# A change to a kernel

A Trainium2 kernel in raw Bass. Each change is traced through the code before it is run; then its result is given, and at the end why.

## The inputs

The reference program's inputs, by name, type and shape:

~~~text
L0_attn_X: float32 [8, 512, 128]
L0_attn_W_in: float32 [128, 4096]
L0_attn_b_in: float32 [4096]
L0_attn_W_out: float32 [1024, 128]
L0_attn_b_out: float32 [128]
L0_ffn_W1: float32 [8, 128, 512]
L0_ffn_b1: float32 [8, 512]
L0_ffn_W2: float32 [8, 512, 128]
L0_ffn_b2: float32 [8, 128]
L0_ffn_Wr: float32 [128, 8]
L0_ffn_br: float32 [8]
L1_attn_W_q: float32 [128, 128]
L1_attn_b_q: float32 [128]
L1_attn_W_k: float32 [128, 128]
L1_attn_b_k: float32 [128]
L1_attn_W_v: float32 [128, 128]
L1_attn_b_v: float32 [128]
L1_attn_W_o: float32 [128, 128]
L1_attn_b_o: float32 [128]
L1_ffn_w_router: float32 [128]
L1_ffn_w_block: float32 [128, 128]
~~~

## The kernel

This version passes the check below. Parts that the changes do not touch are left out, as marked.

~~~python
from contextlib import ExitStack
import numpy as np
import concourse.bass as bass
from concourse import mybir
ALU = mybir.AluOpType
ACT = mybir.ActivationFunctionType
AX = mybir.AxisListType
F32 = mybir.dt.float32
F32R = mybir.dt.float32r
P = 128
B, T, D = 8, 512, 128
NC = T // P
H0, E0 = 16, 64
PAIRS = H0 // 2
QUADS = H0 // 4
ATT_EPS = 1e-4
LN_EPS = 1e-5
NE, FF = 8, 512
NF = FF // P
# ... lines 20 to 23 left out
NQ = B * QUADS
HR = 6
def build(nc, a, out):
# ... lines 27 to 31 left out
    rwd = scratch("routing", (2, NE, T))
    with ExitStack() as ctx:
        def both(name, shape):
            return ctx.enter_context(nc.sbuf_tensor(name, shape, F32))
        ident = both("ident", [P, P])
# ... lines 37 to 48 left out
def product(nc, out, lhsT, rhs, start=True, stop=True):
    for i, (u, v) in enumerate(((0, 0), (1, 0), (0, 1))):
        m = nc.tensor.matmul(out, lhsT[u], rhs[v], start=start and i == 0, stop=stop and i == 2)
    return m
def fill(nc, bank, ident, n):
    for i in range(n):
        nc.tensor.matmul(bank[:, i % NC * P:(i % NC + 1) * P], ident[:, :], ident[:, :], start=True, stop=True)
def build_attention(nc, ctx, a, ident, x1, dsum, drec):
    with ExitStack() as own:
        def sb(name, shape, dt=F32):
            return own.enter_context(nc.sbuf_tensor(name, shape, dt))
        def psum(name, shape):
            return own.enter_context(nc.psum_tensor(name, shape, F32))
        def sem(name):
            return ctx.enter_context(nc.semaphore(name))
# ... lines 64 to 77 stand in the diff
        row_one = sb("row_one", [P, 2, 2])
        row_any = sb("row_any", [P, 2, 2])
# ... lines 80 to 83 left out
        mv = sb("mv", [P, NC, 2])
        std = sb("std", [P, NC])
# ... lines 86 to 97 stand in the diff
        ssum = sb("ssum", [P, 4 * T // P])
        srec = sb("srec", [P, 4 * T // P])
        oT = sb("oT", [P, T])
        xc = sb("xc", [P, NC, D])
        sc = psum("sc", [P, 2, 2, T])
        pj = psum("pj", [P, 3, T])
# ... lines 104 to 110 left out
        s_late_in = sem("s_late_in")
# ... lines 112 to 120 left out
        s_xs = sem("s_xs")
        s_pj = sem("s_pj")
# ... lines 123 to 126 left out
        s_sc = sem("s_sc")
        s_d2 = sem("s_d2")
# ... lines 129 to 135 left out
        s_sum_in = sem("s_sum_in")
        s_rec = sem("s_rec")
# ... lines 138 to 147 stand in the diff
            return range(8) if b == 0 else range(4, 8)
        def bank_uses(j, k):
            names = []
            b, q = divmod(j, QUADS)
            if j + 1 < NQ:
                names += [("p", j + 1, i) for i in (((Q0, K0), (Q1, K1), (G0, G1), ())[k])]
            if k == 0 and 0 <= j - 2 < NQ:
# ... lines 155 to 163 stand in the diff
            if k == 2 and j + 1 < NQ:
                names += [("q2", j + 1), ("k2", j + 1)]
# ... lines 166 to 168 left out
        use = {("turn", 0, 0): 0, ("turn", 0, 1): 1}
        for j in PERIODS:
            for k in range(SLOTS):
                for name in bank_uses(j, k):
                    use[name] = len(use)
# ... lines 174 to 181 left out
        def sync(sp):
            X = a["X"].rearrange("(b c p) d -> b p c d", c=NC, p=P)
            def load_x(tile, b, sem):
                sp.dma_start(tile[:, :, :], X[b]).then_inc(sem, 16)
            load_x(xa, 0, s_xa)
            sp.dma_start(ident[:, :], a["c_ident"]).then_inc(s_ident, 16)
            n = PAIRS * 3 * P
            staged = w[:, 1].rearrange("p u c t -> p (u c t)")
            W = a["W_qkg"].rearrange("p g i e -> p (g i e)")
            sp.dma_start(staged[:, 0:n // QUADS], W[:, 0:n // QUADS]).then_inc(s_w_in, 16)
            sp.dma_start(bqkg[:, :, :], a["b_qkg"]).then_inc(s_in, 16)
# ... lines 193 to 199 stand in the diff
            load_x(xa, 1, s_xa)
            def normalizer(j):
                q = j % QUADS
                sp.wait_ge(s_pj_free, use["sum", j] + 1)
                sp.dma_start(dsum[q], srow[0:P:32, :]).then_inc(s_sum_out, 16)
                sp.wait_ge(s_sum_out, 16 * (j + 1))
                sp.dma_start(ssum[:, :], dsum[q].rearrange("u t -> (u t)").rearrange("(p k) -> p k", p=P)).then_inc(s_sum_in, 16)
# ... lines 207 to 212 stand in the diff
            def store_x1(b):
                sp.wait_ge(s_pj_free, use["out_t", b] + 1)
                sp.dma_start(x1[b], xc[:, :, :]).then_inc(s_x1_out, 16)
                sp.wait_ge(s_x1_out, 16 * (b + 1))
# ... lines 217 to 229 stand in the diff
            pool.wait_ge(s_ones, 2)
            for v in range(2):
                nc.gpsimd.memset(head[64 * v:64 * v + 64, v, :], 1.0).then_inc(s_ones, 1)
            source, hi, lo = weights_to_split()[0]
            pool.wait_ge(s_ones, 4)
            pool.wait_ge(s_wsplit, 1)
            nc.gpsimd.tensor_tensor(lo, source, hi.bitcast(F32), ALU.subtract).then_inc(s_wsplit, 1)
            def squares(j, r):
                g = 2 * j + r
                pool.wait_ge(s_pj_free, use["p", j, 3 * r] + 1)
                if j >= 1:
                    pool.wait_ge(s_pj, use["q2", j - 1] + 1)
                nc.gpsimd.tensor_tensor(sqq[:, r, :], query[:, g % 3, :], query[:, g % 3, :], ALU.mult).then_inc(s_sq, 1)
                pool.wait_ge(s_pj_free, use["p", j, 3 * r + 1] + 1)
                if j >= 1:
                    pool.wait_ge(s_pj, use["k2", j - 1] + 1)
                nc.gpsimd.tensor_tensor(sqk[:, r, :], key[:, g % 3, :], key[:, g % 3, :], ALU.mult).then_inc(s_sq, 1)
            def add_chunks(j, u):
                n = 3 * (4 * j + u)
                pool.wait_ge(s_w, 4 * j + u + 1)
                if j >= 1:
                    pool.wait_ge(s_pj, use["sum", j - 1] + 1)
# ... lines 252 to 255 left out
            def normalize(j):
                q = j % QUADS
                pool.wait_ge(s_bc, 32 * (j + 1))
# ... lines 259 to 279 stand in the diff
                if n >= 3:
                    pe.wait_ge(s_pj_free, n - 2)
                return n % 3
            def turn(b):
                pe.wait_ge(s_xn, NC * (b + 1))
                for h in range(2):
                    n = bank(("turn", b, h))
                    for c in range(2 * h, 2 * h + 2):
                        m = nc.tensor.transpose(pj[:, n, c % 2 * P:(c % 2 + 1) * P], xa[:, c, :], ident[:, :])
                    m.then_inc(s_pj, 1)
            def values(b, n):
# ... lines 291 to 297 stand in the diff
                if q == 0 and i == Q0:
                    pe.wait_ge(s_pj_free, use["turn", b, 1] + 1)
# ... lines 300 to 306 stand in the diff
                    fill(nc, pj[:, n, :], ident, 5)
                pe.wait_ge(s_sq, 4 * j + 4)
                for u in range(4):
                    m = nc.tensor.matmul(pj[32 * u:32 * u + 32, n, :], head[:, u // 2, :], squares[:, u % 2, :],
                                         start=True, stop=True)
                m.then_inc(s_pj, 1)
            def distances(j, k):
# ... lines 314 to 316 left out
                if k == 2:
                    pe.wait_ge(s_pj_free, use["k2", j] + 1)
                halves = [slice(64 * v, 64 * v + 64) for v in range(2)]
                for i in range(2):
                    c = 2 * k % NC + i
# ... lines 322 to 328 stand in the diff
                    for v in range(2):
                        m = nc.tensor.matmul(sc[:, i, v, :], key[halves[v], g % 3, c * P:(c + 1) * P],
                                             query[halves[v], g % 3, :], start=False, stop=True)
                    m.then_inc(s_sc, 1)
            def weighted_values(j, r):
                g = 2 * (j % QUADS) + r
                pe.wait_ge(s_w, 4 * j + 2 * r + 2)
                if j % QUADS == 0 and r == 0:
                    pe.wait_ge(s_pj_free, use["v", j // QUADS, 7] + 1)
# ... lines 338 to 344 left out
            def sums(j):
# ... lines 346 to 349 left out
                for u in range(4):
                    m = nc.tensor.matmul(pj[32 * u:32 * u + 32, n, :], ones[:, :], wsum[:, u, :], start=True, stop=True)
                m.then_inc(s_pj, 1)
            def last_sums():
                n = bank(("sum", NQ - 1))
                pe.wait_ge(s_w, 4 * NQ)
                for c in range(NC):
                    for u in range(4):
                        m = nc.tensor.matmul(pj[32 * u:32 * u + 32, n, :], ones[:, :], w[:, (NQ - 1) % 2, u, c, :],
                                             start=(c == 0), stop=(c == NC - 1))
                m.then_inc(s_pj, 1)
# ... lines 361 to 373 stand in the diff
                pe.wait_ge(s_pj_free, use["out", QUADS * b + QUADS - 1] + 1)
                for c in range(NC):
                    m = nc.tensor.transpose(pj[:, n, c * P:(c + 1) * P], oT[:, c * P:(c + 1) * P], ident[:, :])
                m.then_inc(s_pj, 1)
            def step(j, k):
                b, q = divmod(j, QUADS)
# ... lines 380 to 386 left out
                if k == 0 and 0 <= j - 2 < NQ:
                    sums(j - 2)
# ... lines 389 to 398 stand in the diff
                    squared_lengths(j + 1, "q2", sqq)
# ... lines 400 to 405 stand in the diff
            pe.wait_ge(s_ident, 16)
            fill(nc, pj[:, use["turn", 0, 0], :], ident, 6)
            turn(0)
            fill(nc, pj[:, use["turn", 0, 1] + 1, :], ident, 5)
# ... lines 410 to 415 left out
        def vector(dve):
            def bank(name):
                n = use[name]
                dve.wait_ge(s_pj, n + 1)
                return n % 3
# ... lines 421 to 424 left out
                layernorm_apply(nc, dve, xa, 0, xa, mv, std[:, :], rstd[:, :], b, s_std, s_rstd, s_xn)
            def turned(b):
# ... lines 427 to 435 stand in the diff
                if b == 0 and n == 0:
                    dve.wait_ge(s_late_in, 16 * N_LATE)
                cols = slice(h * T, (h + 1) * T)
                nc.vector.tensor_tensor(vt[:, c, cols], pj[:, bank(("v", b, n)), :], bv[:, cols], ALU.add).then_inc(s_pj_free, 1)
            def projection(j, i):
                q = j % QUADS
                r, part = divmod(i, 3)
                s = (2 * j + r) % 3
                source, bias = pj[:, bank(("p", j, i)), :], bqkg[:, 2 * q + r, part:part + 1]
                if part == 0:
                    nc.vector.tensor_scalar(query[:, s, :], source, bias, -2.0, ALU.add, ALU.mult).then_inc(s_pj_free, 1)
                elif part == 1:
                    nc.vector.tensor_scalar(key[:, s, :], source, bias, None, ALU.add).then_inc(s_pj_free, 1)
                else:
                    if j >= QUADS:
                        dve.wait_ge(s_hT, j - QUADS + 1)
                    nc.vector.tensor_scalar(gT[:, 2 * q + r, :], source, bias, None, ALU.add).then_inc(s_pj_free, 1)
            def row_factors():
# ... lines 454 to 457 left out
                nc.vector.tensor_tensor(row_one[:, :, :], row[:, :, 0:4:2], row[:, :, 1:4:2], ALU.subtract).then_inc(s_row, 1)
                nc.vector.tensor_tensor(row_any[:, :, :], row[:, :, 0:4:2], row[:, :, 1:4:2], ALU.add).then_inc(s_row, 1)
                nc.vector.tensor_tensor(row_low[:, :], row[:, 0, 1:2], row[:, 1, 1:2], ALU.add).then_inc(s_row, 1)
# ... lines 461 to 467 left out
            def high_rows(source, factor, one):
                nc.vector.tensor_scalar(high[:, :], source, factor, one, ALU.mult, ALU.add).then_inc(s_high, 1)
            def query_rows(j):
                if j >= 1:
                    dve.wait_ge(s_pj_free, use["k2", j - 1] + 1)
                source = pj[:, bank(("q2", j)), :]
# ... lines 474 to 477 left out
                nc.vector.scalar_tensor_tensor(qrow[:, j % 2, :], source, row_low[:, 0:1], high[:, :].bitcast(F32),
                                               ALU.mult, ALU.subtract).then_inc(s_pj_free, 1)
            def key_rows(j):
                dve.wait_ge(s_pj_free, use["q2", j] + 1)
                source = pj[:, bank(("k2", j)), :]
                for r in range(2):
                    if r == 1:
# ... lines 485 to 491 stand in the diff
                if j >= 2:
                    dve.wait_ge(s_added, 12 * (j - 2) + 6 * r + 6)
                for i in range(2):
                    c = 2 * k % NC + i
                    dve.wait_ge(s_sc, 8 * j + 2 * k + i + 1)
                    nc.vector.tensor_scalar(w[:, s, 2 * r:2 * r + 2, c, :], sc[:, i, :, :], 0.0, None,
                                            ALU.max).then_inc(s_d2, 1)
            def weighted_values(j, r):
                g = 2 * (j % QUADS) + r
                dve.wait_ge(s_av, 2 * j + r + 1)
                dve.wait_ge(s_pj_free, use["p", j, 3 * r + 2] + 1)
                nc.vector.tensor_tensor(gT[:, g, :], av[:, :], gT[:, g, :], ALU.mult).then_inc(s_gated, 1)
            def sums(j):
                if j >= 1:
                    dve.wait_ge(s_sum_out, 16 * j)
                nc.vector.tensor_scalar(srow[:, :], pj[:, bank(("sum", j)), :], ATT_EPS, None, ALU.add).then_inc(s_pj_free, 1)
            def reciprocals(j):
                dve.wait_ge(s_sum_in, 16 * (j + 1))
                nc.vector.reciprocal(srec[:, :], ssum[:, :]).then_inc(s_rec, 1)
            def output(j):
                n = bank(("out", j))
                if j % QUADS == 0:
                    nc.vector.tensor_scalar(oT[:, :], pj[:, n, :], bout[:, 0:1], None, ALU.add).then_inc(s_pj_free, 1)
                else:
                    dve.wait_ge(s_pj_free, use["out", j - 1] + 1)
                    nc.vector.tensor_tensor(oT[:, :], oT[:, :], pj[:, n, :], ALU.add).then_inc(s_pj_free, 1)
            def add_output(b):
                n = bank(("out_t", b))
                dve.wait_ge(s_xc, 16 * (b + 1))
                nc.vector.tensor_tensor(xc[:, :, :], xc[:, :, :], pj[:, n, :].rearrange("p (c d) -> p c d", c=NC),
                                        ALU.add).then_inc(s_pj_free, 1)
            def step(j, k):
# ... lines 524 to 537 left out
                if k == 1 and q == 1 and b < B:
                    for n in later_values(b):
# ... lines 540 to 549 stand in the diff
                    turned(b + 1)
                if k == 2 and j + 1 < NQ:
# ... lines 552 to 557 stand in the diff
            norm_stats(0)
# ... lines 559 to 562 left out
            for j in range(-1, NQ - 1):
                for k in range(SLOTS):
# ... lines 565 to 573 stand in the diff
                act.wait_ge(s_sqrt, j * 4 + u + 1)
# ... lines 575 to 578 left out
            def weights(j):
                b, q = divmod(j, QUADS)
# ... lines 581 to 592 left out
            nc.scalar.copy(first_hi, first).then_inc(s_wsplit, 1)
            act.wait_ge(s_rest_in, 16)
            nc.scalar.copy(second_hi, second).then_inc(s_rest_h, 1)
            act.wait_ge(s_wv_in, 16)
            nc.scalar.copy(values_hi, values).then_inc(s_rest_h, 1)
            nc.scalar.copy(rest_hi, rest).then_inc(s_rest_h, 1)
            act.wait_ge(s_pj_free, use["p", 0, Q1] + 1)
            nc.scalar.activation(sqq[:, 1, :], query[:, 1, :], ACT.Square).then_inc(s_sq, 1)
# ... lines 601 to 606 stand in the diff
        return sync, gpsimd, tensor, vector, scalar, signals
# ... lines 608 to 615 left out
def layernorm_apply(nc, dve, x, b, xn, mv, std, rstd, n, s_std, s_rstd, s_xn):
# ... lines 617 to 619 left out
    for c in range(NC):
        nc.vector.tensor_scalar(xn[:, c, :], chunk(x, b, c), mv[:, c, 0:1], rstd[:, c:c + 1],
                                ALU.subtract, ALU.mult).then_inc(s_xn, 1)
# ... lines 623 to 627 left out
def build_rest(nc, ctx, a, ident, front, x1, rwd, out, first):
    att_sync, att_gpsimd, att_tensor, att_vector, att_scalar, att = first
    use = att["use"]
    holder, b1, b2, wr, br, etri, stats_f, mv_f, std_f, rstd_f, lg, pr, m4, i4, gt, eq, rank, rw = front
    with ExitStack() as own:
        def sb(name, shape, dt=F32):
            return own.enter_context(nc.sbuf_tensor(name, shape, dt))
        def psum(name, shape):
# ... lines 636 to 650 stand in the diff
        rb = [rb0, rb1]
        wq = sb("wq", [P, D])
        bq = sb("bq", [P, 1])
        wkv = sb("wkv", [P, 2 * D])
        bkv = sb("bkv", [P, 2 * D])
        wo = sb("wo", [P, D])
        bo = sb("bo", [P, D])
        wrt = sb("wrt", [P, D])
        wblk = sb("wblk", [P, D])
# ... lines 660 to 680 left out
        keep = sb("keep", [P, 2, NC])
        w2s = [sb("w2_h", [P, NE * NF // 2, D], F32R), sb("w2_l", [P, NE * NF // 2, D], F32R)]
        hrs = [sb("hr_h", [P, HR // 2, T], F32R), sb("hr_l", [P, HR // 2, T], F32R)]
        eps_dec = sb("eps_dec", [P, NC])
        z = psum("z", [P, 2, T])
        y = psum("y", [P, 2, T])
# ... lines 687 to 693 stand in the diff
        S = {n: ctx.enter_context(nc.semaphore("r_" + n)) for n in names}
        in_w1 = [ctx.enter_context(nc.semaphore(f"s_in_w1_{e}")) for e in range(NE)]
        in_w2 = [ctx.enter_context(nc.semaphore(f"s_in_w2_{e}")) for e in range(NE)]
        NU = NE * NF
        AHEAD = 6
        front_loads = [
            (wr[:, :], a["Wr"]), (br[:, :], a["br"].partition_broadcast(P)),
# ... lines 701 to 712 left out
        def halves(t):
# ... lines 714 to 732 left out
        def in_parts(n):
            return n >= NU and n % 2 == 1
        nat = "p (c d) -> p c d"
        def front_bank(f):
            return y[:, 1, :] if f == 0 else fa[:, :]
# ... lines 738 to 744 stand in the diff
                    sp.dma_start(w2[:, e * NF:(e + 1) * NF, :], a["W2"][e].rearrange("(k p) d -> p k d", p=P)).then_inc(in_w2[e], 16)
            def spread_routing(f):
                sp.wait_ge(S["rwT"], f + 1)
                sp.dma_start(rwd[f % 2], rwT[:, :]).then_inc(S["rwd"], 16)
                sp.wait_ge(S["rwd"], 16 * (f + 1))
# ... lines 750 to 756 stand in the diff
            sp.wait_ge(att["pj_free"], use["p", NQ - 1, 5] + 1)
            sp.dma_start(x_first[:, :, :], x1[0]).then_inc(S["in_x"], 16)
            for dst, src in front_loads:
                sp.dma_start(dst, src).then_inc(S["in_front"], 16)
            load_experts(range(0, 4))
# ... lines 762 to 771 stand in the diff
            store_x1(B - 1)
            sp.dma_start(x[:, (B - 1) * NC:, :], x1[B - 1]).then_inc(S["in_last_x"], 16)
            for dst, src in tail_loads:
                sp.dma_start(dst, src).then_inc(S["in_tail"], 16)
# ... lines 776 to 780 left out
                    spread_routing(t + 3)
# ... lines 782 to 791 stand in the diff
                m = n // 2
                pool.wait_ge(S["hr"], n + 1)
                nc.gpsimd.tensor_tensor(hrs[1][:, m % (HR // 2), :], hr[:, n % HR, :],
                                        hrs[0][:, m % (HR // 2), :].bitcast(F32), ALU.subtract).then_inc(S["lo"], 1)
            last = x[:, (B - 1) * NC:, :]
            pool.wait_ge(S["score_col"], B)
            nc.gpsimd.tensor_tensor(spare(3), last, xn_of(B - 1), ALU.add).then_inc(S["both_ways"], 1)
            pool.wait_ge(S["gel"], B)
            nc.gpsimd.tensor_tensor(spare(4), last, gel_of(B - 1), ALU.add).then_inc(S["both_ways"], 1)
        @block.scalar
        def _(act):
            def root_f(f):
                root(nc, act, std_f[:, :], mv_f, f, S["mv_f"], S["std_f"])
            def turned_f(f):
                act.wait_ge(S["turn_f"], f + 1)
                nc.scalar.copy(xT_f[:, :], front_bank(f)).then_inc(S["xT_f"], 1)
            def exponential(f):
                act.wait_ge(S["chain_f"], N_F * f + 3)
                nc.scalar.activation(pr[:, :, :], lg[:, :, :], ACT.Exp).then_inc(S["exp"], 1)
            def turned_routing(f):
                act.wait_ge(S["rwT_ps"], f + 1)
                if f >= 1:
                    act.wait_ge(S["rwd"], 16 * f)
                nc.scalar.copy(rwT[:, :], front_bank(f)[0:NE, :]).then_inc(S["rwT"], 1)
            def root_t(t, n):
                root(nc, act, std_t[:, :], mv_t, 2 * t + n, S["mv_t"], S["std_t"])
            def turned_t(t, n):
                act.wait_ge(S["turn_t"], 2 * t + n + 1)
                nc.scalar.copy(xT_t[:, :], ta[:, :]).then_inc(S["xT_t"], 1)
# ... lines 821 to 823 left out
            def turned_o1(t):
                act.wait_ge(S["o1T_ps"], t + 1)
                nc.scalar.copy(o1T[:, :], ta[:, :]).then_inc(S["o1T"], 1)
            def gelu(t):
                act.wait_ge(S["blk"], t + 1)
                if t == LATE:
                    act.wait_ge(S["ye"], NE * (t + 1))
                nc.scalar.activation(gel_of(t), tb[:, 0, :].rearrange(nat, c=NC), ACT.Gelu_apprx_tanh).then_inc(S["gel"], 1)
            def hidden(n):
# ... lines 833 to 838 left out
                nc.scalar.activation(hr[:, n % HR, :], z[:, n % 2, :], ACT.Relu, bias=b1[:, n % NU:n % NU + 1]).then_inc(S["hr"], 1)
            def step(b, k):
# ... lines 841 to 846 left out
                if 0 <= t < B:
                    if k == at(t, 11):
                        if t == 0:
                            act.wait_ge(S["in_tail"], 16 * len(tail_loads))
# ... lines 851 to 870 left out
            def others():
# ... lines 872 to 901 left out
        def _(pe):
# ... lines 903 to 991 left out
            def hidden(n):
                b, k = n // NU, n % NU
                if k == 0:
                    pe.wait_ge(S["xs"], 2 * b + 2)
                if n >= 2:
                    pe.wait_ge(S["hr"], n - 1)
                if b == 0 and k % NF == 0:
                    pe.wait_ge(S["w1s"], 2 * (k // NF) + 2)
                product(nc, z[:, n % 2, :], [w[:, k // NF, (k % NF) * P:(k % NF + 1) * P] for w in w1s],
                        [v[:, b % 2, :] for v in xs]).then_inc(S["z"], 1)
            def expert(n):
                b, k, g, i = n // NU, n % NU, n // NF, n % NF
                if i == 0 and g >= 2:
                    pe.wait_ge(S["ye"], g - 1)
                if b == 0 and i == 0:
# ... lines 1007 to 1014 stand in the diff
                    m = product(nc, y[:, g % 2, :], [w[:, k // 2, :] for w in w2s],
                                [v[:, n // 2 % (HR // 2), :] for v in hrs], start=False, stop=(i == NF - 1))
                else:
                    m = nc.tensor.matmul(y[:, g % 2, :], w2[:, k, :], hr[:, n % HR, :], start=(i == 0), stop=(i == NF - 1))
                if i == NF - 1:
                    m.then_inc(S["y"], 1)
            def idle(t, n):
                if t == B - 1:
                    pe.wait_ge(S["ye"], NE * B - 1)
                    fill(nc, y[:, 0, :], ident, n)
            def step(b, k):
# ... lines 1026 to 1029 left out
                if 0 <= t < B:
# ... lines 1031 to 1036 left out
                    if k == at(t, 10):
                        if t == 0:
                            pe.wait_ge(S["in_tail"], 16 * len(tail_loads))
# ... lines 1040 to 1070 left out
                    turn_routing(0)
                if (b, k) == (0, 2):
# ... lines 1073 to 1083 stand in the diff
                    expert(n)
                    if n + AHEAD < B * NU:
# ... lines 1086 to 1092 stand in the diff
            logits(0)
            fill(nc, z[:, 0, :], ident, 4)
# ... lines 1095 to 1100 stand in the diff
                    step(b, k)
        @block.vector
        def _(dve):
# ... lines 1104 to 1109 left out
            def front_stats(f):
                if f == 1:
                    dve.wait_ge(S["in_rest_x"], 16)
                if f == B - 1:
                    dve.wait_ge(S["in_last_x"], 16)
                source, i = (x, f) if f else (x_first, 0)
                layernorm_stats(nc, dve, source, i, stats_f, mv_f, f, S["stats_f"], S["mv_f"], holder[:, :])
            def front_norm(f):
                source, i = (x, f) if f else (x_first, 0)
# ... lines 1119 to 1143 left out
            def routing(f):
# ... lines 1145 to 1148 left out
                V.tensor_tensor(rw[:, :, :], rw[:, :, :], over(i4, NE), ALU.mult).then_inc(S["rw"], 1)
            def hand_over(f):
                dve.wait_ge(S["xT_f"], f + 1)
                V.tensor_copy(xs[0][:, f % 2, :], xT_f[:, :]).then_inc(S["xs"], 1)
                dve.wait_ge(S["xs"], 2 * f + 1)
                V.tensor_tensor(xs[1][:, f % 2, :], xT_f[:, :], xs[0][:, f % 2, :].bitcast(F32), ALU.subtract).then_inc(S["xs"], 1)
            def add_experts(t):
                dve.wait_ge(S["yT_ps"], t + 1)
                xc = x[:, t * NC:(t + 1) * NC, :]
# ... lines 1158 to 1184 left out
            def add_bias(t):
                xc = x[:, t * NC:(t + 1) * NC, :]
                lt(t, V.tensor_tensor(xc, xc, every(bo, NC), ALU.add))
            def add_linear(t):
                xc = x[:, t * NC:(t + 1) * NC, :]
# ... lines 1190 to 1199 left out
            def token_ranks(t, c):
                dve.wait_ge(S["score_ps"], t + 1)
                if t == 0 and c == 0:
                    V.memset(above[:, 2, 0:1], 0.0).then_inc(S["none"], 1)
                    dve.wait_ge(S["none"], 1)
# ... lines 1205 to 1215 left out
            def kept(t):
                lr(t, V.tensor_reduce(place_t[:, :], above[:, :, :].rearrange("p i c -> p c i"), AX.X, ALU.add))
                ins = V.tensor_scalar(keep[:, 1, :], place_t[:, :], float(KEEP), None, ALU.is_ge)
                if t == B - 1:
                    ins.then_inc(S["keep"], 1)
# ... lines 1221 to 1225 left out
            def last_result():
                dve.wait_ge(S["both_ways"], 2)
                for c in range(NC):
                    dve.wait_ge(S["others"], c + 1)
# ... lines 1230 to 1236 left out
            def split_w1(e):
                dve.wait_ge(in_w1[e], 16)
                V.tensor_copy(w1s[0][:, e, :], w1[:, e, :]).then_inc(S["w1s"], 1)
                dve.wait_ge(S["w1s"], 2 * e + 1)
                V.tensor_tensor(w1s[1][:, e, :], w1[:, e, :], w1s[0][:, e, :].bitcast(F32), ALU.subtract).then_inc(S["w1s"], 1)
            def split_w2(e):
                chunks = slice(NF // 2 * e, NF // 2 * (e + 1))
                source = w2[:, NF * e + 1:NF * (e + 1):2, :]
                V.tensor_copy(w2s[0][:, chunks, :], source).then_inc(S["w2s"], NF // 2)
                dve.wait_ge(S["w2s"], NF * e + NF // 2)
                V.tensor_tensor(w2s[1][:, chunks, :], source, w2s[0][:, chunks, :].bitcast(F32),
                                ALU.subtract).then_inc(S["w2s"], NF // 2)
            def weigh(g):
                b, e = g // NE, g % NE
                dve.wait_ge(S["y"], g + 1)
                if e == 0:
                    dve.wait_ge(S["rb"], 16 * (b + 1))
                    if b >= 1:
# ... lines 1255 to 1260 stand in the diff
                b, e = g // NE, g % NE
                if e:
                    dve.wait_ge(S["ye"], g + 1)
                    V.tensor_tensor(yT[:, :], yT[:, :], ye[:, :], ALU.add).then_inc(S["ya"], 1)
            def step(b, k):
                t, u, f = b - 1, b - 2, b + 1
                n = b * NU + k
                if k % NF == 1 and 0 <= n // NF - 2 < B * NE:
                    weigh(n // NF - 2)
# ... lines 1270 to 1281 left out
                if 0 <= t < B:
                    if k == 9:
                        if t == 0:
                            dve.wait_ge(S["in_tail"], 16 * len(tail_loads))
                            dve.wait_ge(S["ones2"], 1)
                            V.reciprocal(eps_dec[:, :], dec[:, :]).then_inc(S["eps_dec"], 1)
                            dve.wait_ge(S["eps_dec"], 1)
                            V.tensor_scalar(eps_dec[:, :], eps_dec[:, :], LIN_EPS, None, ALU.mult).then_inc(S["eps_dec"], 1)
# ... lines 1290 to 1326 left out
                    if k == 26:
                        routing(f)
# ... lines 1329 to 1350 stand in the diff
            front_stats(0)
            for k in range(1, 4):
                att_step(NQ - 1, k)
# ... lines 1354 to 1360 stand in the diff
            split_w1(0)
            dve.wait_ge(S["in_front"], 16 * len(front_loads))
# ... lines 1363 to 1365 left out
            expert_ranks(0)
            routing(0)
# ... lines 1368 to 1373 stand in the diff
                for k in range(NU):
                    step(b, k)
def constants():
# ... lines 1377 to 1381 left out
    head = np.arange(D) // E1
# ... lines 1383 to 1418 left out
~~~

## The check

Each version is built for the chip and then run in the instruction-level simulator with its race detector on. The run must end, and the outputs must be finite and agree with the reference within bounds. A version can fail by a data race, a semaphore race, a deadlock, NaN or inf, wrong values, a read of memory that it has not written, or a refusal by the build. The simulator fills memory that was never written with NaN and refuses most reads of bytes that still belong to an earlier tile. The race detector takes semaphore waits and drains, with what follows from them, as order. Queue order serves between TensorE's matmuls and transposes, except in the row-tile case below; on another engine it does not order a compute instruction's write after an earlier compute instruction's read, whatever the distance. It also counts as data races, when nothing orders them, two engines on one PSUM bank and 32-partition quadrant, reads included; two matmuls from different row tiles of one tiling mode into one bank and quadrant; and two Pool instructions in which different Q7 cores both read or both write the same 16 partitions, the cores being counted from each operand's start partition. A wait on an engine's compute instruction covers its earlier compute instructions. Most reads of SBUF or PSUM bytes last written under another tensor's name are refused, padding included.

## Change 1, to the kernel above

~~~diff
--- before.py
+++ after.py
@@ -64,14 +64,14 @@
         wqkg = [sb("wqkg_h", [P, PAIRS, 3, P], F32R), sb("wqkg_l", [P, PAIRS, 3, P], F32R)]
         wv = [sb("wv_h", [P, H0 * E0], F32R), sb("wv_l", [P, H0 * E0], F32R)]
         bv = sb("bv", [P, H0 * E0])
-        xs = [sb("xh", [P, 2, T], F32R), sb("xl", [P, 2, T], F32R)]
+        xs = [sb("xh", [P, T], F32R), sb("xl", [P, T], F32R)]
         xa = sb("xa", [P, NC, D])
         query = sb("query", [P, 3, T])
         key = sb("key", [P, 3, T])
         sqq = sb("sqq", [P, 2, T])
         sqk = sb("sqk", [P, 2, T])
         qrow = sb("qrow", [P, 2, T], F32R)
-        krow = sb("krow", [P, 2, 2, T], F32R)
+        krow = sb("krow", [P, 2, T], F32R)
         high = sb("high", [P, T], F32R)
         head = sb("head", [P, 2, 32])
         row = sb("row", [P, 2, 4])
@@ -86,12 +86,18 @@
         rstd = sb("rstd", [P, NC])
         holder = sb("holder", [P, 1])
         w = sb("w", [P, 2, 4, NC, T])
-        wout = sb("wout", [P, PAIRS, D])
+        wout_h = sb("wout_h", [P, PAIRS, D], F32R)
+        with ExitStack() as until_split:
+            wout_f = until_split.enter_context(nc.sbuf_tensor("wout", [P, PAIRS, D], F32))
+        wout = [wout_h, sb("wout_l", [P, PAIRS, D], F32R)]
         bqkg = sb("bqkg", [P, PAIRS, 3])
         bout = sb("bout", [P, 1])
         ones = sb("ones", [P, 32])
         gT = sb("gT", [P, PAIRS, T])
-        hT = sb("hT", [P, 2, 2, T])
+        with ExitStack() as until_split:
+            hT = until_split.enter_context(nc.sbuf_tensor("hT", [P, 2, 2, T], F32))
+        hT_l = sb("hT_l", [P, 2, 2, T], F32R)
+        hT_h = sb("hT_h", [P, 2, T], F32R)
         vt = sb("vt", [P, NC, H0 * E0])
         wsum = sb("wsum", [P, 4, T])
         srow = sb("srow", [P, T])
@@ -138,10 +144,13 @@
         s_rec_out = sem("s_rec_out")
         s_bc = sem("s_bc")
         s_hT = sem("s_hT")
+        s_hT_h = sem("s_hT_h")
+        s_hT_l = sem("s_hT_l")
+        s_wout = sem("s_wout")
         s_xc = sem("s_xc")
         s_x1_out = sem("s_x1_out")
         N_LATE = 3
-        PERIODS = range(-1, NQ + 3)
+        PERIODS = range(-1, NQ + 4)
         SLOTS = 4
         Q0, K0, G0, Q1, K1, G1 = range(6)
         def later_values(b):
@@ -155,9 +164,9 @@
                 names.append(("sum", j - 2))
             if k == 1 and q == 1 and b < B:
                 names += [("v", b, n) for n in later_values(b)]
-            if k == 1 and 0 <= j - 3 < NQ:
-                names.append(("out", j - 3))
-            if k == 2 and q == 2 and b >= 1:
+            if k == 2 and 0 <= j - 4 < NQ:
+                names.append(("out", j - 4))
+            if k == 3 and q == 3 and b >= 1:
                 names.append(("out_t", b - 1))
             if k == 2 and q == 2 and b + 1 < B:
                 names += [("turn", b + 1, h) for h in range(2)]
@@ -193,7 +202,7 @@
             sp.dma_start(staged[:, n // QUADS:n], W[:, n // QUADS:]).then_inc(s_rest_in, 16)
             sp.dma_start(staged[:, n:n + H0 * E0], a["W_v"]).then_inc(s_wv_in, 16)
             sp.dma_start(bv[:, :], a["b_v"].partition_broadcast(P)).then_inc(s_late_in, 16)
-            sp.dma_start(wout[:, :, :], a["W_out"].rearrange("(g p) d -> p g d", p=P)).then_inc(s_late_in, 16)
+            sp.dma_start(wout_f[:, :, :], a["W_out"].rearrange("(g p) d -> p g d", p=P)).then_inc(s_late_in, 16)
             sp.dma_start(bout[:, :], a["b_out"].rearrange("(p o) -> p o", o=1)).then_inc(s_late_in, 16)
             load_x(xc, 0, s_xc)
             sp.wait_ge(s_pj, use["turn", 0, 1] + 1)
@@ -207,6 +216,8 @@
                 sp.wait_ge(s_rec, j + 1)
                 sp.dma_start(drec[q].rearrange("r v t -> (r v t)").rearrange("(p k) -> p k", p=P), srec[:, :]).then_inc(s_rec_out, 16)
                 sp.wait_ge(s_rec_out, 16 * (j + 1))
+                if j >= 2:
+                    sp.wait_ge(s_pj, use["out", j - 2] + 1)
                 for v in range(2):
                     sp.dma_start(hT[64 * v:64 * v + 64, j % 2, :, :],
                                  drec[q, :, v, :].partition_broadcast(64)).then_inc(s_bc, 16)
@@ -217,13 +228,13 @@
             for j in range(NQ - 3):
                 normalizer(j)
                 b, q = divmod(j, QUADS)
-                if q == 0 and b >= 1:
+                if q == 2 and b >= 1:
                     store_x1(b - 1)
                     load_x(xc, b, s_xc)
                 if q == 2 and b + 2 < B:
                     sp.wait_ge(s_pj, use["turn", b + 1, 1] + 1)
                     load_x(xa, b + 2, s_xa)
-            return normalizer, store_x1
+            return normalizer, store_x1, lambda b: load_x(xc, b, s_xc)
         def gpsimd(pool):
             nc.gpsimd.memset(ones[:, :], 1.0).then_inc(s_ones, 1)
             nc.gpsimd.memset(head[:, :, :], 0.0).then_inc(s_ones, 1)
@@ -259,21 +270,38 @@
                 pool.wait_ge(s_gated, 2 * (j + 1))
                 nc.gpsimd.tensor_tensor(hT[:, j % 2, :, :], hT[:, j % 2, :, :],
                                         gT[:, 2 * q:2 * q + 2, :], ALU.mult).then_inc(s_hT, 1)
+            def low_part(j):
+                pool.wait_ge(s_hT_h, j + 1)
+                nc.gpsimd.tensor_tensor(hT_l[:, j % 2, :, :], hT[:, j % 2, :, :], hT_h[:, :, :].bitcast(F32),
+                                        ALU.subtract).then_inc(s_hT_l, 1)
+            def last_parts(j):
+                pool.wait_ge(s_hT, j + 1)
+                pool.wait_ge(s_pj, use["out", j - 1] + 1)
+                nc.gpsimd.tensor_copy(hT_h[:, :, :], hT[:, j % 2, :, :]).then_inc(s_hT_h, 1)
+                low_part(j)
             for j in range(-1, NQ):
-                if 0 <= j - 3 < NQ:
-                    normalize(j - 3)
                 if j + 1 < NQ:
                     squares(j + 1, 0)
+                    if 0 <= j - 4:
+                        low_part(j - 4)
                     if j >= 0:
                         squares(j + 1, 1)
+                elif j == NQ - 1:
+                    low_part(j - 4)
                 if j == -1:
                     for k, (source, hi, lo) in enumerate(weights_to_split()[1:]):
                         pool.wait_ge(s_rest_h, k + 1)
                         nc.gpsimd.tensor_tensor(lo, source, hi.bitcast(F32), ALU.subtract).then_inc(s_rest_l, 1)
-                if 0 <= j - 1 < NQ:
-                    for u in range(4):
+                if j == 1:
+                    pool.wait_ge(s_wout, 1)
+                    nc.gpsimd.tensor_tensor(wout[1][:, :, :], wout_f[:, :, :], wout[0][:, :, :].bitcast(F32),
+                                            ALU.subtract).then_inc(s_wout, 1)
+                for u in range(4):
+                    if 0 <= j - 1 < NQ:
                         add_chunks(j - 1, u)
-            return normalize
+                if 0 <= j - 2 < NQ:
+                    normalize(j - 2)
+            return normalize, low_part, last_parts
         def tensor(pe):
             def bank(name):
                 n = use[name]
@@ -291,7 +319,7 @@
                 c, h = divmod(n, 2)
                 if n == 0 and b == 0:
                     pe.wait_ge(s_rest_l, 2)
-                product(nc, pj[:, bank(("v", b, n)), :], [x[:, b % 2, c * P:(c + 1) * P] for x in xs],
+                product(nc, pj[:, bank(("v", b, n)), :], [x[:, c * P:(c + 1) * P] for x in xs],
                         [v[:, h * T:(h + 1) * T] for v in wv]).then_inc(s_pj, 1)
             def projection(j, i):
                 b, q = divmod(j, QUADS)
@@ -300,7 +328,7 @@
                 if i == Q0 and j in (1, 2):
                     pe.wait_ge(s_rest_l, 2 * j - 1)
                 product(nc, pj[:, bank(("p", j, i)), :], [m[:, 2 * q + i // 3, i % 3, :] for m in wqkg],
-                        [x[:, b % 2, :] for x in xs]).then_inc(s_pj, 1)
+                        [x[:, :] for x in xs]).then_inc(s_pj, 1)
             def squared_lengths(j, name, squares):
                 n = bank((name, j))
                 if j == 0 and name == "q2":
@@ -322,7 +350,7 @@
                     if 8 * j + 2 * k >= 2:
                         pe.wait_ge(s_d2, 8 * j + 2 * k + i - 1)
                     for v in range(2):
-                        nc.tensor.matmul(sc[:, i, v, :], krow[halves[v], j % 2, g % 2, c * P:(c + 1) * P],
+                        nc.tensor.matmul(sc[:, i, v, :], krow[halves[v], g % 2, c * P:(c + 1) * P],
                                          qrow[halves[v], j % 2, :], start=True, stop=False)
                 for i in range(2):
                     c = 2 * k % NC + i
@@ -361,13 +389,11 @@
             def output(j):
                 n = bank(("out", j))
                 if j == 0:
-                    pe.wait_ge(s_late_in, 16 * N_LATE)
-                if j == NQ - 3:
-                    fill(nc, pj[:, n, :], ident, 4)
-                pe.wait_ge(s_hT, j + 1)
+                    pe.wait_ge(s_wout, 2)
+                pe.wait_ge(s_hT_l, j + 1)
                 for r in range(2):
-                    m = nc.tensor.matmul(pj[:, n, :], wout[:, 2 * (j % QUADS) + r, :], hT[:, j % 2, r, :],
-                                         start=(r == 0), stop=(r == 1))
+                    m = product(nc, pj[:, n, :], [w[:, 2 * (j % QUADS) + r, :] for w in wout],
+                                [hT_h[:, r, :], hT_l[:, j % 2, r, :]], start=(r == 0), stop=(r == 1))
                 m.then_inc(s_pj, 1)
             def turn_output(b):
                 n = bank(("out_t", b))
@@ -389,10 +415,8 @@
                 if k == 1 and q == 1 and b < B:
                     for n in later_values(b):
                         values(b, n)
-                if k == 1 and 0 <= j - 3 < NQ:
-                    output(j - 3)
-                if k == 2 and q == 2 and b >= 1:
-                    turn_output(b - 1)
+                if k == 2 and 0 <= j - 4 < NQ:
+                    output(j - 4)
                 if k == 2 and q == 2 and b + 1 < B:
                     turn(b + 1)
                 if k == 2 and j + 1 < NQ:
@@ -400,6 +424,8 @@
                     squared_lengths(j + 1, "k2", sqk)
                 if k == 3 and 0 <= j - 1 < NQ:
                     weighted_values(j - 1, 1)
+                if k == 3 and q == 3 and b >= 1:
+                    turn_output(b - 1)
                 if k == 3 and q == 0 and 1 <= b < B:
                     for n in range(4):
                         values(b, n)
@@ -427,9 +453,9 @@
                 for h in range(2):
                     n = bank(("turn", b, h))
                     half = slice(h * T // 2, (h + 1) * T // 2)
-                    nc.vector.tensor_copy(xs[0][:, b % 2, half], pj[:, n, 0:T // 2]).then_inc(s_xs, 1)
+                    nc.vector.tensor_copy(xs[0][:, half], pj[:, n, 0:T // 2]).then_inc(s_xs, 1)
                     dve.wait_ge(s_xs, 2 * b + h + 1)
-                    nc.vector.tensor_tensor(xs[1][:, b % 2, half], pj[:, n, 0:T // 2], xs[0][:, b % 2, half].bitcast(F32),
+                    nc.vector.tensor_tensor(xs[1][:, half], pj[:, n, 0:T // 2], xs[0][:, half].bitcast(F32),
                                             ALU.subtract).then_inc(s_pj_free, 1)
             def values(b, n):
                 c, h = divmod(n, 2)
@@ -485,7 +511,7 @@
                         dve.wait_ge(s_high, 4 * j + 3)
                     high_rows(source, row_any[:, r, 1:2], row_one[:, r, 0:1])
                     dve.wait_ge(s_high, 4 * j + 2 * r + 2)
-                    nc.vector.scalar_tensor_tensor(krow[:, j % 2, r, :], source, row[:, r, 3:4], high[:, :].bitcast(F32),
+                    nc.vector.scalar_tensor_tensor(krow[:, r, :], source, row[:, r, 3:4], high[:, :].bitcast(F32),
                                                    ALU.mult, ALU.subtract).then_inc((s_high, s_pj_free)[r], 1)
             def distances(j, k):
                 s, r = j % 2, k // 2
@@ -540,10 +566,8 @@
                         values(b, n)
                     if b + 1 < B:
                         norm_stats(b + 1)
-                if k == 1 and 0 <= j - 3 < NQ:
-                    output(j - 3)
-                if k == 2 and q == 2 and b >= 1:
-                    add_output(b - 1)
+                if k == 2 and 0 <= j - 4 < NQ:
+                    output(j - 4)
                 if k == 2 and 0 <= j - 2 < NQ:
                     reciprocals(j - 2)
                 if k == 2 and q == 2 and b + 1 < B:
@@ -552,6 +576,8 @@
                     query_rows(j + 1)
                 if k == 3 and 0 <= j - 1 < NQ:
                     weighted_values(j - 1, 1)
+                if k == 3 and q == 3 and b >= 1:
+                    add_output(b - 1)
                 if k == 3 and q == 0 and 1 <= b < B:
                     for n in range(4):
                         values(b, n)
@@ -565,9 +591,16 @@
                     step(j, k)
             return step, weighted_values, sums, reciprocals, output, add_output
         def scalar(act):
+            def high_part(j):
+                act.wait_ge(s_hT, j + 1)
+                if j >= 1:
+                    act.wait_ge(s_pj, use["out", j - 1] + 1)
+                nc.scalar.copy(hT_h[:, :, :], hT[:, j % 2, :, :]).then_inc(s_hT_h, 1)
             def square_roots(j):
                 for u in range(4):
                     r, v = divmod(u, 2)
+                    if u == 2 and j >= 3:
+                        high_part(j - 3)
                     act.wait_ge(s_d2, 8 * j + 4 * r + 4)
                     nc.scalar.activation(w[:, j % 2, u, :, :], w[:, j % 2, u, :, :], ACT.Sqrt).then_inc(s_sqrt, 1)
             def logarithm(j, u):
@@ -601,6 +634,9 @@
             act.wait_ge(s_pj_free, use["p", 0, K1] + 1)
             nc.scalar.activation(sqk[:, 1, :], key[:, 1, :], ACT.Square).then_inc(s_sq, 1)
             for j in range(NQ - 1):
+                if j == 1:
+                    act.wait_ge(s_late_in, 16 * N_LATE)
+                    nc.scalar.copy(wout[0][:, :, :], wout_f[:, :, :]).then_inc(s_wout, 1)
                 weights(j)
             return square_roots, logarithm, power
         signals = {"use": use, "pj": s_pj, "pj_free": s_pj_free, "d2": s_d2, "added": s_added, "gated": s_gated, "x1_out": s_x1_out}
@@ -636,15 +672,15 @@
             return own.enter_context(nc.psum_tensor(name, shape, F32))
         w1 = sb("w1", [P, NE, FF])
         w2 = sb("w2", [P, NE * NF, D])
+        x_first = sb("x_first", [P, NC, D])
+        xs = [sb("xs_h", [P, 2, T], F32R), sb("xs_l", [P, 2, T], F32R)]
+        w1s = [sb("w1_h", [P, NE, FF], F32R), sb("w1_l", [P, NE, FF], F32R)]
         hr = sb("hr", [P, HR, T])
-        x_first = sb("x_first", [P, NC, D])
-        rwT = sb("rwT", [NE, T])
-        w1s = [sb("w1_h", [P, NE, FF], F32R), sb("w1_l", [P, NE, FF], F32R)]
-        xs = [sb("xs_h", [P, 2, T], F32R), sb("xs_l", [P, 2, T], F32R)]
         xn_f = sb("xn_f", [P, NC, D])
         xT_f = sb("xT_f", [P, T])
+        rwT = sb("rwT", [NE, T])
+        rb0 = sb("rb0", [P, NE, T])
         ye = sb("ye", [P, T])
-        rb0 = sb("rb0", [P, NE, T])
         yT = sb("yT", [P, T])
         x = sb("x", [P, B * NC, D])
         rb1 = sb("rb1", [P, NE, T])
@@ -687,7 +723,7 @@
         tb = psum("tb", [P, 2, T])
         ta = psum("ta", [P, T])
         fa = psum("fa", [P, T])
-        names = """w2s both_ways keep others none lo chain_l eps_dec in_x in_b2 in_rest_x in_last_x in_front in_tail ones2 w1s chain_f chain_t
+        names = """w2s rb_late both_ways keep others none lo chain_l eps_dec in_x in_b2 in_rest_x in_last_x in_front in_tail ones2 w1s chain_f chain_t
                  stats_f mv_f std_f rstd_f xn_f turn_f xT_f logits exp rw rwT_ps rwT rwd rb xs z hr y ye ya yT_ps
                  stats_t mv_t std_t rstd_t xn_t turn_t xT_t qT_ps qT kv_ps kv kvm_ps kvm nd_ps o1 o1T_ps o1T y1_ps
                  score_col score_ps blk gel res out_dma""".split()
@@ -738,7 +774,7 @@
         block = ctx.enter_context(nc.Block())
         @block.sync
         def _(sp):
-            normalizer, store_x1 = att_sync(sp)
+            normalizer, store_x1, load_xc = att_sync(sp)
             def load_experts(es):
                 for e in es:
                     sp.dma_start(w1[:, e, :], a["W1"][e]).then_inc(in_w1[e], 16)
@@ -750,7 +786,9 @@
                 if f == 0:
                     sp.wait_ge(att["added"], 12 * (NQ - 1))
                     sp.wait_ge(att["gated"], 2 * (NQ - 1))
-                sp.dma_start(rb[f % 2][:, :, :], rwd[f % 2].partition_broadcast(P)).then_inc(S["rb"], 16)
+                    sp.dma_start(rb0[:, 0:NE - 2, :], rwd[0, 0:NE - 2].partition_broadcast(P)).then_inc(S["rb"], 16)
+                else:
+                    sp.dma_start(rb[f % 2][:, :, :], rwd[f % 2].partition_broadcast(P)).then_inc(S["rb"], 16)
             def store(t):
                 sp.wait_ge(S["res"], t + 1)
                 sp.dma_start(out[t].rearrange("(c p) d -> p c d", p=P), res_of(t)).then_inc(S["out_dma"], 16)
@@ -762,10 +800,13 @@
             normalizer(NQ - 3)
             load_experts(range(4, NE))
             sp.dma_start(b2[:, :], a["b2"].rearrange("e d -> d e"), allow_slow_non_contiguous=True).then_inc(S["in_b2"], 16)
+            store_x1(B - 2)
+            load_xc(B - 1)
             normalizer(NQ - 2)
             spread_routing(0)
             sp.wait_ge(att["pj"], use["sum", NQ - 1] + 1)
             sp.wait_ge(att["gated"], 2 * NQ)
+            sp.dma_start(rb0[:, NE - 2:, :], rwd[0, NE - 2:].partition_broadcast(P)).then_inc(S["rb_late"], 16)
             sp.dma_start(x[:, 0:(B - 1) * NC, :].rearrange("p (b c) d -> p b c d", c=NC),
                          x1[0:B - 1].rearrange("b p c d -> p b c d")).then_inc(S["in_rest_x"], 16)
             normalizer(NQ - 1)
@@ -782,10 +823,13 @@
             sp.wait_ge(S["out_dma"], 16 * B)
         @block.gpsimd
         def _(pool):
-            normalize = att_gpsimd(pool)
-            normalize(NQ - 3)
+            normalize, low_part, last_parts = att_gpsimd(pool)
+            low_part(NQ - 4)
+            last_parts(NQ - 3)
             normalize(NQ - 2)
+            last_parts(NQ - 2)
             normalize(NQ - 1)
+            last_parts(NQ - 1)
             pool.wait_ge(att["x1_out"], 16 * B)
             nc.gpsimd.memset(kv[:, :, 2 * D:2 * D + 1], 1.0).then_inc(S["ones2"], 1)
             for n in range(NU + 1, B * NU, 2):
@@ -1007,8 +1051,8 @@
                     pe.wait_ge(in_w2[g], 16)
                 if n == NF:
                     pe.wait_ge(S["rwT"], 1)
-                if n == NU + 1:
-                    pe.wait_ge(S["w2s"], NE * NF)
+                if b == 1 and i == 1:
+                    pe.wait_ge(S["w2s"], NF * (k // NF + 1))
                 pe.wait_ge(S["hr"], n + 1)
                 if in_parts(n):
                     pe.wait_ge(S["lo"], (n - NU) // 2 + 1)
@@ -1073,11 +1117,13 @@
                     weighted_values(NQ - 1, 1)
                 if (b, k) == (0, 3):
                     last_sums()
-                if (b, k) == (0, 7):
+                if (b, k) == (0, 4):
+                    output(NQ - 3)
+                if (b, k) == (0, 10):
                     output(NQ - 2)
-                if (b, k) == (0, 16):
+                if (b, k) == (0, 19):
                     output(NQ - 1)
-                if (b, k) == (0, 18):
+                if (b, k) == (0, 22):
                     turn_output(B - 1)
                 if b < B:
                     n = b * NU + k
@@ -1086,7 +1132,6 @@
                         hidden(n + AHEAD)
             weighted_values, sums, last_sums, output, turn_output = att_tensor(pe)
             sums(NQ - 2)
-            output(NQ - 3)
             turn_f(0)
             fill(nc, z[:, 0, :], ident, 3)
             pe.wait_ge(S["in_front"], 16 * len(front_loads))
@@ -1095,6 +1140,8 @@
             for n in range(AHEAD):
                 if n == 2:
                     weighted_values(NQ - 1, 0)
+                if n == 4:
+                    output(NQ - 4)
                 hidden(n)
             for b in range(B + 2):
                 for k in range(NU):
@@ -1255,6 +1302,8 @@
                         dve.wait_ge(S["yT_ps"], b)
                 elif g >= 2:
                     dve.wait_ge(S["ya"], (NE - 1) * b + e - 1)
+                if g == NE - 2:
+                    dve.wait_ge(S["rb_late"], 16)
                 V.scalar_tensor_tensor(yT[:, :] if e == 0 else ye[:, :], y[:, g % 2, :], b2[:, e:e + 1],
                                        rb[b % 2][:, e, :], ALU.add, ALU.mult).then_inc(S["ye"], 1)
             def add_weighed(g):
@@ -1329,22 +1378,26 @@
                 if (b, k) == (0, 4):
                     weighted_values(NQ - 1, 1)
                     sums(NQ - 1)
+                if (b, k) == (0, 5):
+                    output(NQ - 3)
+                if (b, k) == (0, 4):
                     for e in range(5, NE):
                         split_w1(e)
                 if (b, k) == (0, 8):
+                    dve.wait_ge(S["in_b2"], 16)
+                if (b, k) == (0, 11):
+                    reciprocals(NQ - 1)
+                if (b, k) == (0, 12):
                     output(NQ - 2)
-                    dve.wait_ge(S["in_b2"], 16)
-                if (b, k) == (0, 12):
-                    reciprocals(NQ - 1)
-                if (b, k) == (0, 20):
+                if (b, k) == (0, 22):
                     output(NQ - 1)
-                if (b, k) == (0, 21):
+                if (b, k) == (0, 24):
                     add_output(B - 1)
-                if b == 0 and k >= 24:
-                    if k == 24:
+                if 28 <= n < 28 + NE:
+                    if n == 28:
                         dve.wait_ge(att["x1_out"], 16 * B)
-                    dve.wait_ge(in_w2[k - 24], 16)
-                    split_w2(k - 24)
+                    dve.wait_ge(in_w2[n - 28], 16)
+                    split_w2(n - 28)
             att_step, weighted_values, sums, reciprocals, output, add_output = att_vector(dve)
             att_step(NQ - 1, 0)
             dve.wait_ge(S["in_x"], 16)
@@ -1354,7 +1407,6 @@
             dve.wait_ge(att["added"], 12 * (NQ - 1))
             front_norm(0)
             sums(NQ - 2)
-            output(NQ - 3)
             dve.wait_ge(S["turn_f"], 1)
             V.tensor_copy(xT_f[:, :], front_bank(0)).then_inc(S["xT_f"], 1)
             hand_over(0)
@@ -1368,6 +1420,7 @@
             weighted_values(NQ - 1, 0)
             split_w1(2)
             reciprocals(NQ - 2)
+            output(NQ - 4)
             split_w1(3)
             split_w1(4)
             for b in range(B + 2):
~~~

### Trace

1. The diff, hunk by hunk.
- `xs` and `krow` lose a buffer.
- `wout` splits into `wout_h`/`wout_l`, with `wout_l` on the freed bytes of `wout_f`. `hT_l` likewise reuses the bytes of `hT`. `hT_h` is new, with one slot.
- `s_hT_h`, `s_hT_l` and `s_wout` are added. `out` moves to slot 2 of step j+4, and `out_t` to slot 3 with q==3.
- SP waits on `use["out", j - 2]` before the hT loads, and the `store_x1`/`load_x(xc)` pair moves.
- Pool is reordered, with `low_part`, `last_parts` and `normalize(j - 2)`. ScalarE gains `high_part` and the wout copy.
- The rest's tensors are reordered, rb0 is loaded in two parts (`rb_late`), `split_w2` is spread over n=28..35, and the tail's outputs and reciprocals are moved.

2. `xs`, single slot: does `turned(b+1)` overwrite operands still being read? At q==2, k==2 the last projections of batch b (G0, G1 of j+1) stand before `turn` in `bank_uses`. DVE waits for `s_pj` of the turn, which covers them. PE waits on `use["turn", b, 1]` before the next Q0. Closed.

3. `krow`, single slot: `distances(j,3)` reads `krow[..., 1, ...]`. `key_rows(j+1)` must free its bank after `query_rows(j+1)` at k==2 and before the k==3 values. Its call lies in left-out lines 524 to 537. If DVE's `distances(j,3)` precedes it, the wait on `s_sc` of 8j+8 orders the overwrite. No fault can be shown here.

4. `wout`: the DMA writes `wout_f`. ScalarE waits `s_late_in` 48 and writes `wout_h` (s_wout 1). Pool waits 1 and writes `wout_l` in place, element on element within each core (s_wout 2). PE waits 2. The names are read only as last written. Closed.

5. hT life for one j:
- The two DMAs write both partition halves of `hT[j%2]`, and `normalize` multiplies in place (s_hT j+1).
- `high_part` waits s_hT j+1 and out(j-1), then writes `hT_h`.
- `low_part` waits s_hT_h j+1 and writes `hT_l`; PE waits s_hT_l j+1.
- The DMA of j+2 waits out(j), so every reader of the slot is finished.

The single `hT_h` slot is guarded because out(j-1) followed `low_part(j-1)`. Closed.

6. Deadlock in the loop: `normalize(j)` at the end of Pool iteration j+2 needs DMA(j), which needs out(j-2) at PE step j+2, k 2. That needs `low_part(j-2)`, earlier in the same Pool iteration, and `high_part(j-2)`, in `square_roots(j+1)`. That one needs `normalize(j-2)` from iteration j. No cycle is seen.

7. `s_bc` is one counter for all j; Pool waits `32 * (j + 1)`. Can DMA(j+1) increment it before Pool's wait for j is met? In the middle, DMA(j+1) needs out(j-1), which needs `low_part(j-1)` in Pool iteration j+3, after `normalize(j)` in iteration j+2. For j=0, DMA(1) has no out wait. DVE's `projection(4, G0)` waits s_hT 1 at step 3, k 2, and by bank order it precedes `reciprocals(1)`. Closed for the loop.

8. The same question at the tail, with NQ=32. Pool runs `low_part(28)`, `last_parts(29)`, `normalize(30)`, `last_parts(30)`, `normalize(31)`, `last_parts(31)`.
- DMA(30) needs out(28), hence `low_part(28)`, which follows `normalize(29)`. Ordered.
- DMA(31) needs out(29), hence `last_parts(29)`, which stands before `normalize(30)`. This wait does not order it after Pool's wait for 32*31 = 992.
- DMA(31) also needs s_rec 32. `reciprocals(NQ - 1)` now runs at (0, 11), before `output(NQ - 2)` at (0, 12). The old code had `output(NQ - 2)` at 8 and reciprocals at 12, so out(30), hence `normalize(30)`, came first.

9. Other routes to that order: between normalizers 30 and 31, SP waits on rwT, rwd, added 372, gated 62, the last sum and gated 64. None comes from Pool after `normalize(30)`. DVE's printed waits from (0, 0) up to (0, 11) are those of `weighted_values(NQ - 1, 1)`, the sum and `split_w1(e)` for experts 5 to 7 at (0, 4), out(29), in_b2 and `weigh(0)` at k 9, which needs only y 1 (PE step 3). PE reaches output(30) at (0, 10). The left-out DVE lines for f=1 could wait on later PE work, but nothing printed does. So the two hT DMAs of j=31 can raise `s_bc` while those of j=30 are unfinished. The Trainium skill's DMA page says completion is not FIFO per issuing engine and warns of two in-flight DMAs sharing a semaphore in just this way.

10. Banks and counts at the tail: the uses run sum30, out28, sum31, out29, out30, out31, out_t7. PERIODS ends at j=35, where q=3 and b=8 give out_t7. PE and DVE follow that order. Closed.

11. Overlays, in bytes per partition:
- The rest's w1 and w2 end at 32768, x_first at 34816, xs at 43008, w1s at 75776, hr at 88064 and rwT at 94208. rb0 spans 94208..110592.
- The attention w starts a little above 73728+256, so its slot 1 starts near 107 thousand. rb0's first six experts end at 106496, below it. The last two wait for sum 31 and gated 64, and `weigh(6)` waits `rb_late`.
- hr lies on w slot 0, but z(0) follows `hand_over(0)`, and DVE has waited added 12*31.
- rb1 (131072..147456) now covers part of wout. Its load follows `routing(1)` at (0, 26), after DVE's output(31) at (0, 22).

All are ordered.

12. `split_w2` raises w2s by 2+2 per expert; PE waits 4(e+1) at i==1 of batch 1. Expert 5 is split at n=33, while PE there needs only expert 0. No deadlock.

13. The printed code orders the new buffers and overlays. The one unclosed place is `s_bc` at j=30 and 31, where Pool's wait for 992 can be met by increments of the later DMAs. That rests on vector order and needs no unlucky value. A left-out DVE wait before (0, 11) or the unseen place of `key_rows` could change the picture. The forecast is a semaphore race.

Verdict before the run: it fails with a semaphore race (chance of passing: 30 in 100).

### Result

The version passed the check. It also gave the right result on a Trainium2 chip.

## Why change 1 passed

A near version failed with a data race:

~~~text
PsumBankConflict: PSUM bank conflict (core 0): PE WRITE(z) and the earlier DVE READ(sc) both use PSUM bank 0, partitions 0-31, and nothing orders them: the earlier instruction is DVE instruction #1028 and engine PE is only synchronized with DVE instructions through #1026.
Prior Instruction I-12899 : DVE TensorScalarPtr wait:S[s_sc]>=255 out=[dt.float32@w_set+13312:[[16384, 128], [2048, 2], [1, 512]]] in=[dt.float32@sc_set:[[2048, 128], [1, 1024]], 0] op0=AluOpType.max reverse0=False op1=AluOpType.bypass reverse1=False apply_transpose=False is_tensor_scalar_addr=False is_scalar_tensor_tensor=False is_tensor_tensor_scan=False negate_second_output=False  update:S[s_d2]++1
[cut]
~~~

From that version to this one:

~~~diff
--- before.py
+++ after.py
@@ -1133,5 +1133,4 @@
             weighted_values, sums, last_sums, output, turn_output = att_tensor(pe)
             sums(NQ - 2)
-            fill(nc, z[:, 0, :], ident, 4)
             turn_f(0)
             fill(nc, z[:, 0, :], ident, 3)
~~~

The place nearest to breaking is the start of the dense phase on TensorE. The change takes `output(NQ - 3)` out from between `sums(NQ - 2)` and `turn_f(0)`, and `z` takes over PSUM bank 0 from `sc`. In this version the first matmul into `z` shown there is `fill(nc, z[:, 0, :], ident, 3)`, after `turn_f(0)`.

The near version put `fill(nc, z[:, 0, :], ident, 4)` before `turn_f(0)`. The message pairs that PE write with DVE #1028, waiting `s_sc` for 255: `8 * j + 2 * k + i + 1` with j=31, k=3, i=0. That read raises `s_d2` to 255, while TensorE's last printed wait in those distances is `8 * j + 2 * k + i - 1` = 254. `sums(NQ - 2)` evidently added nothing past #1026.

VectorE runs `att_step(NQ - 1, k)` through k=3 before `front_norm(0)`. `turn_f(0)` transposes that result, so its wait, whose line is left out, likely covers the last `sc` reads. The deciding rule, two engines on one bank and quadrant needing an order, is in the check, the message and the skill's PSUM page.

The simulator found no race, and the separate chip run gave the right result.

The trace in hindsight. Step 9 went wrong. It took "completion is not FIFO per issuing engine" to leave the `hT` loads of j=30 open while those of j=31 issue. It did not follow the DMAs between them that are waited for by semaphore. It also said that `weigh(0)` needs only y 1, which is false: at `e == 0` the printed code has `dve.wait_ge(S["rb"], 16 * (b + 1))` as well, a wait on the rb0 load that SP issues in `spread_routing(0)`, after the `hT` loads of j=30.

`sp.wait_ge(s_rec, j + 1)` at j=31 needs `reciprocals(31)`, which has `dve.wait_ge(s_sum_in, 16 * (j + 1))`, 512. The `ssum` load behind that count is issued by SP after the loads of j=30 and spans 128 partitions, so by the skill's DMA page it uses 16 engines. The same page says each engine's increment lands only after every earlier write from that engine. The page's counterexample is a later DMA on one engine.

So on the chip `s_bc` should stand at 992 before the loads of j=31 start. Whether the detector used this route or another is not printed; the pass shows only that it found the order sufficient.

No step visited bank 0 at the hand-over from `sc` to `z`, though step 1 should have marked the removed `output(NQ - 3)` there.

To carry over. When DMAs of successive trips share a semaphore, follow every wait between them, including one on a later DMA that uses all 16 engines, before calling the count open. When a block leaves the point where one PSUM tensor gives way to another, check which wait precedes the first write to the new one.
